# A change to a kernel

A Trainium2 kernel in raw Bass. Each change is traced through the code before it is run; then its result is given, and at the end why.

## The inputs

The reference program's inputs, by name, type and shape:

~~~text
x: float32 [1, 1024, 128]
ctx_1024: float32 [1, 6404, 128]
mask_BxSxS2_bk1: bool [1, 1024, 6404]
L0_xattn_Wq: float32 [128, 128]
L0_xattn_bq: float32 [128]
L0_xattn_Wk: float32 [128, 128]
L0_xattn_bk: float32 [128]
L0_xattn_Wv: float32 [128, 128]
L0_xattn_bv: float32 [128]
L0_xattn_Wo: float32 [128, 128]
L0_xattn_bo: float32 [128]
L0_ffn_gate_w: float32 [8, 128]
L0_ffn_w1: float32 [512, 8, 128]
L0_ffn_b1: float32 [8, 512]
L0_ffn_w2: float32 [128, 8, 512]
L0_ffn_b2: float32 [8, 128]
~~~

## The kernel

This version passes the check below. Parts that the changes do not touch are left out, as marked.

~~~python
import concourse.bass as bass
from concourse import mybir
from contextlib import ExitStack
F32 = mybir.dt.float32
BF16 = mybir.dt.bfloat16
U8 = mybir.dt.uint8
U16 = mybir.dt.uint16
I32 = mybir.dt.int32
ACT = mybir.ActivationFunctionType
ALU = mybir.AluOpType
AX = mybir.AxisListType
P = 128
S, D, H = 1024, 128, 16
HD = D // H
S2 = 6404
E, F = 8, 512
QT = S // P
FT = F // P
T = -(-S2 // P)
PAD = T * P - S2
KW = T * P
SCALE = float(HD) ** -0.5
BIG = 2.0 ** 100
# ... lines 24 to 29 stand in the diff
        def sb(name, shape, dt):
            return es.enter_context(nc.sbuf_tensor(name, shape, dt))
        def sem(name):
            return es.enter_context(nc.semaphore(name))
        kparts_dram = nc.dram_tensor("kparts_dram", (3, P, P), BF16, kind="Internal").ap()
        qparts_dram = nc.dram_tensor("qparts_dram", (3, P, S), BF16, kind="Internal").ap()
        mask_u8 = sb("mask_u8", [P, QT, KW], U8)
        ctx_sb = sb("ctx_sb", [P, T, D], F32)
        x_sb = sb("x_sb", [P, QT, D], F32)
        arenaA = sb("arenaA", [P, 4096], F32)
        arenaB = sb("arenaB", [P, 4, 1024], F32)
        qS = sb("qS", [P, H, S], BF16)
        arenaC = sb("arenaC", [P, 1664], F32)
        wT = sb("wT", [P, 4, D], F32)
# ... lines 44 to 46 left out
        w1T = sb("w1T", [P, E, FT, P], F32)
        w2T = sb("w2T", [P, E, FT, D], F32)
        brow = sb("brow", [1, 4, D], F32)
        ones = sb("ones", [P, 512], F32)
        ident = sb("ident", [P, P], F32)
        identb = sb("identb", [P, P], BF16)
        nbig = sb("nbig", [P, P], BF16)
        maskT = sb("maskT", [P, 2, S], BF16)
        stat = sb("stat", [P, 6, QT], F32)
        cbuf = sb("cbuf", [P, D], F32)
        cT = sb("cT", [P, P], F32)
        kres = sb("kres", [P, 2, P], F32)
        kparts = sb("kparts", [P, 3, P], BF16)
        knext = sb("knext", [P, H, P], BF16)
# ... lines 61 to 66 stand in the diff
        hot = sb("hot", [64, 64], F32)
        plan = sb("plan", [1, 72], I32)
        s2row = sb("s2row", [1, P], F32)
# ... lines 70 to 76 left out
        tmax = peak[:, 0:128].rearrange("p (h t) -> p h t", t=QT)
        rmax = peak[:, 768:896].rearrange("p (h t) -> p h t", t=QT)
        mres = peak[:, 128:384].rearrange("p (a k) -> p a k", a=2)
        mparts = peak[:, 384:576].bitcast(BF16).rearrange("p (c k) -> p c k", c=3)
        mpT = peak[:, 576:768].bitcast(BF16).rearrange("p (c k) -> p c k", c=3)
        xn = arenaA[:, 0:1024].rearrange("p (t d) -> p t d", d=D)
# ... lines 83 to 88 stand in the diff
        gate_raw = early[0:E, 1536:1664]
        b1_raw = early[0:E, 1664:2176]
# ... lines 91 to 97 stand in the diff
        x2 = after[:, 0:1024].rearrange("p (t d) -> p t d", d=D)
        xn2 = after[:, 1024:2048].rearrange("p (t d) -> p t d", d=D)
        x2T = after[:, 2048:3072]
        ctxq = after[:, 3072:4096].rearrange("p (t d) -> p t d", d=D)
        ctxqT = after[:, 4096:5120]
# ... lines 103 to 108 stand in the diff
        bank = es.enter_context(nc.psum_tensor("bank", [P, 8, 512], F32))
        maskT_ps = bank[:, 7, :].bitcast(BF16)
        b6 = bank[:, 6, :]
        names = ("x_in w_in row_in gate_in b1_in b2_in w1_in w2_in ctx_in ctxpad mask_in pad const ln "
                 "sqrt xnT_ps xT_sb q_ps q_sb qw qr qzero wt_ps wt_sb wtb_ps wtb_sb "
                 "and_ cs cs_ps cs_sb pl_ps pl_sb plan_ready act_ev pe_w acc0 "
# ... lines 115 to 122 stand in the diff
        def _(sp):
            sp.dma_start(x_sb[:, :, :], x.rearrange("a (p t) d -> p (a t) d", t=QT)).then_inc(s["x_in"], 16)
            for i, w in enumerate((Wq, Wk, Wv, Wo)):
# ... lines 126 to 131 stand in the diff
            sp.wait_ge(s["q_sb"], 4)
            sp.dma_start(qparts_dram.rearrange("c p q -> p c q"), qparts[:, :, :]).then_inc(s["qw"], 16)
            sp.wait_ge(s["qw"], 16)
            sp.wait_ge(s["qzero"], 1)
            for c in range(NC):
                sp.dma_start(qS[c * HD:(c + 1) * HD, :, :],
                             qparts_dram[c // 3, :, :].rearrange("(h d) q -> d h q", d=HD)).then_inc(s["qr"], 16)
            def key_rows(i, chain, written, read, copied):
                sp.wait_ge(chain, i * 4 + 4)
                sp.dma_start(kparts_dram.rearrange("c p k -> p c k"), kparts[:, :, :]).then_inc(written, 16)
                sp.wait_ge(written, i * 16 + 16)
                sp.sem_inc(s["sp_at"], 1)
                sp.wait_ge(copied, i + 1)
                for c in range(NC):
                    sp.dma_start(knext[c * HD:(c + 1) * HD, :, :],
                                 kparts_dram[c % 3, :, :].rearrange("(h d) k -> d h k", d=HD)).then_inc(read, 16)
# ... lines 148 to 171 stand in the diff
            nc.gpsimd.memset(ident[:, :], 0.0).then_inc(s["const"], 1)
            pool.wait_ge(s["const"], 1)
            nc.gpsimd.affine_select(out=ident[:, :], in_=ident[:, :], compare_op=ALU.not_equal, fill=1.0,
                                    base=0, pattern=[[-1, P]], channel_multiplier=1).then_inc(s["const"], 1)
            nc.gpsimd.memset(ones[:, :], 1.0).then_inc(s["const"], 1)
            nc.gpsimd.memset(s2row[:, :], float(S2)).then_inc(s["const"], 1)
            pool.wait_ge(s["const"], 4)
            nc.gpsimd.tensor_copy(identb[:, :], ident[:, :]).then_inc(s["const"], 1)
            nc.gpsimd.memset(nbig[:, :], 0.0).then_inc(s["const"], 1)
            nc.gpsimd.memset(tri[:, :], 1.0).then_inc(s["const"], 1)
            pool.wait_ge(s["const"], 7)
            nc.gpsimd.affine_select(out=nbig[:, :], in_=nbig[:, :], compare_op=ALU.not_equal, fill=-BIG,
                                    base=0, pattern=[[-1, P]], channel_multiplier=1).then_inc(s["const"], 1)
            nc.gpsimd.affine_select(out=tri[:, :], in_=tri[:, :], compare_op=ALU.is_gt, fill=0.0,
                                    base=0, pattern=[[1, 64]], channel_multiplier=-1).then_inc(s["const"], 1)
            nc.gpsimd.iota(iota_s[:, :], [[1, 64]], base=0, channel_multiplier=0,
                           allow_small_or_imprecise_dtypes=True).then_inc(s["const"], 1)
            nc.gpsimd.iota(iota_p[:, :], [[0, 1]], base=0, channel_multiplier=1,
                           allow_small_or_imprecise_dtypes=True).then_inc(s["const"], 1)
            nc.gpsimd.iota(iota_e[:, :], [[0, QT], [1, E]], base=0, channel_multiplier=0,
                           allow_small_or_imprecise_dtypes=True).then_inc(s["const"], 1)
            nc.gpsimd.memset(mask_u8[:, :, 0:PAD], 1).then_inc(s["pad"], 1)
            nc.gpsimd.memset(ctx_sb[:, 0, :], 0.0).then_inc(s["ctxpad"], 1)
            pool.wait_ge(s["ctxpad"], 1)
            pool.dma_start(ctx_sb[PAD:P, 0, :], ctx_in[0, 0:P - PAD, :]).then_inc(s["ctx_in"], 16)
            nc.gpsimd.memset(qS[64:P, :, :].bitcast(F32), 0.0).then_inc(s["qzero"], 1)
# ... lines 198 to 213 stand in the diff
                pool.wait_ge(ct, i + 1)
# ... lines 215 to 226 stand in the diff
            c = [0]
            def step(ins):
                c[0] += 1
                ins.then_inc(done, 1)
                dve.wait_ge(done, c[0])
            mean, var, root, inv, t1 = (stat[:, k, :] for k in range(5))
            step(nc.vector.tensor_reduce(mean, xin, axis=AX.X, op=ALU.add))
# ... lines 234 to 245 left out
        def parts3(dve, dst, src, res, chain, base):
            nc.vector.tensor_copy(dst[0], src).then_inc(chain, 1)
            dve.wait_ge(chain, base + 1)
            nc.vector.tensor_tensor(res[0], src, dst[0], ALU.subtract).then_inc(chain, 1)
            dve.wait_ge(chain, base + 2)
            nc.vector.tensor_copy(dst[1], res[0]).then_inc(chain, 1)
            dve.wait_ge(chain, base + 3)
            nc.vector.tensor_tensor(dst[2], res[0], dst[1], ALU.subtract).then_inc(chain, 1)
        @block.vector
        def _(dve):
            dve.wait_ge(s["x_in"], 16)
            layer_norm(dve, x_sb[:, :, :], xn, sq, s["ln"], s["sqrt"])
            for k in range(2):
                dve.wait_ge(s["xnT_ps"], k + 1)
                nc.vector.tensor_copy(xT[:, 512 * k:512 * k + 512], bank[:, k, :]).then_inc(s["xT_sb"], 1)
# ... lines 261 to 276 stand in the diff
                dve.wait_ge(s["and_"], c)
                nc.vector.tensor_tensor(av[:, :, 0:w], av[:, :, 0:w], av[:, :, w:2 * w], ALU.bitwise_and).then_inc(s["and_"], 1)
                c += 1
            dve.wait_ge(s["and_"], c)
            ab = and_acc[:, :].bitcast(U8).rearrange("p (t b) -> p t b", b=P)[:, :, 0:4]
            nc.vector.tensor_reduce(cnt4[:, :], ab, axis=AX.X, op=ALU.add).then_inc(s["pl_sb"], 1)
            dve.wait_ge(s["pl_ps"], 1)
            nc.vector.tensor_scalar(tcol[0:T, 0:1], b6[0:T, 0:1], 4.0 * P - 0.5, None, ALU.is_lt).then_inc(s["pl_sb"], 1)
            dve.wait_ge(s["pl_ps"], 2)
            nc.vector.tensor_copy(tcol[0:T, 1:2], b6[0:T, 1:2]).then_inc(s["pl_sb"], 1)
            dve.wait_ge(s["pl_sb"], 3)
# ... lines 288 to 295 stand in the diff
            dve.wait_ge(s["cs_ps"], 2)
            nc.vector.tensor_copy(vsrow[:, :], b6[0:1, 256:384]).then_inc(s["cs_sb"], 1)
# ... lines 298 to 341 stand in the diff
                key_parts(i, s["ct"], s["ctsb"], s["kv"], s["kch"])
            def key_copy(i):
                dve.wait_ge(s["kr"], i * 144 + 144)
                nc.vector.tensor_copy(kcur[:, :, :], knext[:, :, :]).then_inc(s["kc"], 1)
# ... lines 346 to 348 left out
            def value_copy():
                nc.vector.tensor_copy(vcur[:, :, 0:HD], b6[:, 2 * P:3 * P].rearrange("p (h d) -> p h d", d=HD)).then_inc(s["vc"], 1)
            def add(i, k):
                dve.wait_ge(s["pv"], i * 8 + k + 3)
                dve.wait_ge(s["ac"], i * 8 + k + 2)
# ... lines 354 to 360 stand in the diff
            value_copy()
            mask_copy(0)
            with dve.Fori(0, n) as i:
                for k in range(8):
                    if k >= 1:
                        add(i, k - 1)
# ... lines 367 to 370 left out
                    if k == 6:
                        dve.wait_ge(s["qk"], i * 16 + 16)
                        key_copy(i + 1)
                add(i, 7)
                value_copy()
            dve.wait_ge(s["ac"], n * 8 + 2)
            nc.vector.memset(stat[:, 5, :], 0.0).then_inc(s["fin_x"], 1)
            for hf in range(2):
# ... lines 379 to 385 stand in the diff
                if hf:
                    dve.wait_ge(s["u_dve"], 5)
                nc.vector.tensor_scalar(flag, U[:, :, HD], 0.0, None, ALU.is_equal).then_inc(s["u_dve"], 1)
                dve.wait_ge(s["u_dve"], c0 + 1)
                nc.vector.scalar_tensor_tensor(weight, flag, float(S2), U[:, :, HD], ALU.mult, ALU.add).then_inc(s["u_dve"], 1)
# ... lines 391 to 393 left out
                last.then_inc(s["u_dve"], 1)
                dve.wait_ge(s["u_dve"], c0 + 3)
                nc.vector.tensor_tensor(cq, tmp, U[:, :, 0:HD], ALU.add)
                nc.vector.reciprocal(inv, weight).then_inc(s["u_dve"], 1)
                dve.wait_ge(s["u_dve"], c0 + 4)
                nc.vector.tensor_tensor(cq, cq, over(inv), ALU.mult).then_inc(s["u_dve"], 1)
# ... lines 400 to 438 left out
            for k in range(2):
                dve.wait_ge(s["gT_ps"], k + 1)
                nc.vector.tensor_copy(epi_e[:, 512 * k:512 * k + 512], bank[0:E, k, :]).then_inc(s["gT_sb"], 1)
            dve.wait_ge(s["b2ps"], 1)
            nc.vector.tensor_tensor(x2, x2, bank[:, 2:4, :].rearrange("p a (t d) -> p (a t) d", d=D), ALU.add).then_inc(s["yacc"], 1)
            for e in range(E):
                for t in range(QT):
                    dve.wait_ge(s["yps"], e * QT + t + 1)
                    dve.wait_ge(s["yacc"], max(1, (e - 1) * QT + t + 2))
                    last = nc.vector.scalar_tensor_tensor(x2[:, t, :], bank[:, 6 + t % 2, 0:P], ge[9][:, t, e:e + 1], x2[:, t, :],
                                                          ALU.mult, ALU.add).then_inc(s["yacc"], 1)
        @block.scalar
        def _(act):
            act.wait_ge(s["ln"], 6)
            nc.scalar.activation(stat[:, 2, :], stat[:, 1, :], ACT.Sqrt).then_inc(s["sqrt"], 1)
            act.wait_ge(s["wt_ps"], 1)
            nc.scalar.activation(wT[:, :, :], bank[:, 4, :].rearrange("p (a b) -> p a b", a=4), ACT.Copy).then_inc(s["wt_sb"], 1)
# ... lines 456 to 465 stand in the diff
            with act.Fori(0, n) as i:
                for u in range(16):
                    act.wait_ge(s["qk"], i * 16 + u + 1)
# ... lines 469 to 476 stand in the diff
                for k in range(2 * FT):
                    c = e * 2 * FT + k
                    act.wait_ge(s["hps"], c + 1)
                    if e >= 2 and k == 0:
                        act.wait_ge(s["yps"], (e - 1) * QT)
                    nc.scalar.activation(hT[:, e % 2, k // 2, 512 * (k % 2):512 * (k % 2) + 512], bank[:, 4 + c % 2, :],
                                         ACT.Gelu_apprx_tanh, bias=b1T[:, k // 2, e:e + 1]).then_inc(s["hact"], 1)
        @block.tensor
        def _(pe):
            mm = nc.tensor.matmul
            pe.wait_ge(s["const"], 12)
# ... lines 488 to 498 left out
            for k in range(2):
                pe.wait_ge(s["xT_sb"], k + 1)
                mm(bank[:, 2 + k, :], wT[:, 0, :], xT[:, 512 * k:512 * k + 512], start=True, stop=False)
                last = mm(bank[:, 2 + k, :], brow[0:1, 0, :], ones[0:1, :], start=False, stop=True)
            last.then_inc(s["q_ps"], 1)
            pe.wait_ge(s["gate_in"], 16)
            pe.wait_ge(s["b1_in"], 16)
            last = nc.tensor.transpose(bank[:, 5, 0:E], gate_raw[:, :], ident[0:E, 0:E])
            for a in range(FT):
# ... lines 508 to 523 stand in the diff
            mm(b6[0:T, 1:2], tri[0:T, 0:T], tcol[0:T, 0:1], start=True, stop=True).then_inc(s["pl_ps"], 1)
# ... lines 525 to 530 stand in the diff
            mm(b6[0:1, 256:384], csT[:, :], wT[:, 2, :], start=True, stop=True).then_inc(s["cs_ps"], 1)
            pe.wait_ge(s["cs_sb"], 3)
            mm(b6[:, 384:512], ones[0:1, 0:P], vsrow[0:1, :], start=True, stop=False)
            mm(b6[:, 384:512], s2row[0:1, :], brow[0:1, 2, :], start=False, stop=True).then_inc(s["cs_ps"], 1)
            pe.wait_ge(s["cs_sb"], 4)
            pe.wait_ge(s["plan_ready"], 1)
            pe.wait_ge(s["pl_sb"], 5)
            n = pe.value_load(plan[0:1, 64:65], min_val=1, max_val=T)
            def project(i, cb, ct, ctsb, kv, values):
                pe.wait_ge(cb, i + 1)
                nc.tensor.transpose(b6[:, 0:P], cbuf[:, :], ident[:, :]).then_inc(ct, 1)
                pe.wait_ge(ctsb, i + 1)
                mm(b6[:, P:2 * P], wT[:, 1, :], cT[:, :], start=True, stop=False)
                last = mm(b6[:, P:2 * P], brow[0:1, 1, :], ones[0:1, 0:P], start=False, stop=True)
                if values:
                    mm(b6[:, 2 * P:3 * P], cT[:, :], wT[:, 2, :], start=True, stop=False)
# ... lines 547 to 578 stand in the diff
            def scores(i, u, ui, tile_of):
                pe.wait_ge(s["ex"], i * 16 + ui + 1)
                kk = u // 2
                for a in range(2):
# ... lines 583 to 585 left out
                    last = mm(o, kcur[:, h, :], qS[:, h, cols], start=False, stop=True)
                last.then_inc(s["qk"], 1)
            def mask_turn(i):
                pe.wait_ge(s["mb"], i + 1)
                for t in range(QT):
                    last = nc.tensor.transpose(maskT_ps[:, t * P:(t + 1) * P], mbf[:, t, :], identb[:, :])
# ... lines 592 to 598 stand in the diff
            scores(0, 1, 1, 0)
            with pe.Fori(0, n) as i:
                for k in range(8):
# ... lines 602 to 607 left out
                    pe.wait_ge(s["ac"], i * 8 + k + 1)
                    if k == 0:
                        pe.wait_ge(s["vc"], i + 1)
                    for j in range(4):
                        last = mm(bank[32 * j:32 * j + 32, 4 + k % 2, :], vcur[:, 4 * (k // 2) + j, :],
                                  arenaB[:, (2 * k + j // 2) % 4, 512 * (j % 2):512 * (j % 2) + 512], start=True, stop=True,
                                  tile_position=(0, 32 * j))
                    last.then_inc(s["pv"], 1)
                    if k == 1:
# ... lines 617 to 622 stand in the diff
                for t in range(4):
                    for gg in range(4):
                        q = (4 * hf + t) * P
                        last = nc.tensor.transpose(bank[:, 4 * hf + t, gg * P:(gg + 1) * P], accU[:, gg, q:q + P], ident[:, :])
                last.then_inc(s["u_ps"], 1)
            for t in range(QT):
                pe.wait_ge(s["u_dve"], 5 * (t // 4) + 5)
# ... lines 630 to 641 stand in the diff
                if t % 4 == 3:
                    last.then_inc(s["x2T_ps"], 1)
            pe.wait_ge(s["x2T_sb"], 2)
            for t in range(QT):
                last = mm(bank[:, 2, t * E:(t + 1) * E], x2T[:, t * P:(t + 1) * P], gateT[:, :], start=True, stop=True)
            last.then_inc(s["lg"], 1)
            def up(e):
                for k in range(2 * FT):
                    c = e * 2 * FT + k
                    if c >= 2:
                        pe.wait_ge(s["hact"], c - 1)
                    mm(bank[:, 4 + c % 2, :], w1T[:, e, k // 2, :], x2T[:, 512 * (k % 2):512 * (k % 2) + 512],
                       start=True, stop=True).then_inc(s["hps"], 1)
# ... lines 655 to 696 left out
~~~

## The check

Each version is built for the chip and then run in the instruction-level simulator with its race detector on. The run must end, and the outputs must be finite and agree with the reference within bounds. A version can fail by a data race, a semaphore race, a deadlock, NaN or inf, wrong values, a read of memory that it has not written, or a refusal by the build. The simulator fills memory that was never written with NaN and refuses most reads of bytes that still belong to an earlier tile. The race detector takes semaphore waits and drains, with what follows from them, as order. Queue order serves between TensorE's matmuls and transposes, except in the row-tile case below; on another engine it does not order a compute instruction's write after an earlier compute instruction's read, whatever the distance. It also counts as data races, when nothing orders them, two engines on one PSUM bank and 32-partition quadrant, reads included; two matmuls from different row tiles of one tiling mode into one bank and quadrant; and two Pool instructions in which different Q7 cores both read or both write the same 16 partitions, the cores being counted from each operand's start partition. A wait on an engine's compute instruction covers its earlier compute instructions. Most reads of SBUF or PSUM bytes last written under another tensor's name are refused, padding included.

## Change 1, to the kernel above

~~~diff
--- before.py
+++ after.py
@@ -24,6 +24,9 @@
 EPS = 1e-5
 GATE_STEPS = 18
 NC = 9
+CHUNKS = -(-T // 4)
+BOUND = 40.0
+CTX_CUTS = [(1, 12), (12, 24), (24, 36), (36, T)]
 SHIFT_ROW = 96
 def build(nc, x, ctx_in, mask, Wq, bq, Wk, bk, Wv, bv, Wo, bo, gate_w, w1, b1, w2, b2, out):
     with ExitStack() as es:
@@ -61,6 +64,9 @@
         vcur = sb("vcur", [P, H, 32], F32)
         cnt4 = sb("cnt4", [P, T], F32)
         tcol = sb("tcol", [64, 4], F32)
+        headsel = sb("headsel", [P, H], F32)
+        norms = sb("norms", [H, 24], F32)
+        bound = sb("bound", [1, 4], F32)
         tri = sb("tri", [64, 64], F32)
         iota_s = sb("iota_s", [64, 64], F32)
         iota_p = sb("iota_p", [64, 1], F32)
@@ -83,6 +89,7 @@
         sq = arenaA[:, 1024:2048].rearrange("p (t d) -> p t d", d=D)
         qres = [arenaA[:, 1024:2048]]
         qparts = arenaA[:, 2048:3584].bitcast(BF16).rearrange("p (c q) -> p c q", c=3)
+        ctx_cT = w2T[:, :, :, :].rearrange("p e a d -> p (e a d)")[:, 0:1024].rearrange("p (b k) -> p b k", b=2)
         early = w2T[:, :, :, :].rearrange("p e a d -> p (e a d)")
         xT = early[:, 0:1024]
         wraw = early[:, 1024:1536].rearrange("p (a d) -> p a d", a=4)
@@ -91,7 +98,7 @@
         and_acc = arenaC[:, 0:KW // 4].bitcast(I32)
         kcur = arenaC[:, 0:1024].bitcast(BF16).rearrange("p (h k) -> p h k", h=H)
         mbf = arenaC[:, 1024:1536].bitcast(BF16).rearrange("p (t k) -> p t k", t=QT)
-        w2raw = arenaA[:, :].rearrange("p (e f) -> p e f", e=E)
+        w2raw = qS[:, 0:8, :].rearrange("p h q -> p (h q)").bitcast(F32).rearrange("p (e f) -> p e f", e=E)
         accU = arenaA[:, :].rearrange("p (g q) -> p g q", g=4)
         w1raw = arenaB[:, :, :].rearrange("p a (e d) -> p a e d", e=E)
         after = ctx_sb[:, :, :].rearrange("p t d -> p (t d)")
@@ -103,6 +110,7 @@
         sq2 = after[:, 5120:6144].rearrange("p (t d) -> p t d", d=D)
         g = after[:, 5120:5888].rearrange("p (a b) -> p a b", a=12)
         epi_e = after[0:E, 3072:4096]
+        squares = early[:, 2176:3200].rearrange("p (b k) -> p b k", b=2)
         hT = mask_u8[:, :, :].rearrange("p t k -> p (t k)").bitcast(F32)[:, 0:8192].rearrange(
             "p (b t q) -> p b t q", b=2, t=FT)
         maskw = mask_u8[:, :, :].bitcast(I32)
@@ -115,8 +123,9 @@
                  "m_cb m_ct m_ctsb m_kv m_kch m_kw m_kr m_kc m_mb m_qk m_red m_max m_fin m_finT m_finsb shift "
                  "cb ct ctsb kv kch kw kr kc vc mb mt mc qk ex pv ac "
                  "u_ps u_dve cq_ps cq_sb at_ps x2s ln2 sqrt2 x2T_ps x2T_sb lg gt gtexp gT_ps gT_sb "
-                 "hps hact yps yacc b2ps moe outs kinit vinit fin_x sp_at pool_at").split()
+                 "hps hact yps yacc b2ps moe outs kinit vinit fin_x sp_at pool_at dve_at pe_at hs qn_ps qn kn_ps kn bd bd_ps bd_sqrt bd_row kones sqr cc_ps cc_sb kk_ps qk_end").split()
         s = {n: sem(n) for n in names}
+        ctx_in_s = [sem(f"ctx_in{k}") for k in range(len(CTX_CUTS))]
         mask_in = [sem(f"mask_in{t}") for t in range(QT)]
         block = es.enter_context(nc.Block())
         @block.sync
@@ -126,6 +135,9 @@
                 sp.dma_start(wraw[:, i, :], w).then_inc(s["w_in"], 16)
             for i, b in enumerate((bq, bk, bv, bo)):
                 sp.dma_start(brow[0:1, i, :], b.rearrange("(a n) -> a n", a=1)).then_inc(s["row_in"], 16)
+            c = ctx_in[0, P - PAD:S2, :].rearrange("(t p) d -> p t d", p=P)
+            for k, (t0, t1) in enumerate(CTX_CUTS):
+                sp.dma_start(ctx_sb[:, t0:t1, :], c[:, t0 - 1:t1 - 1, :]).then_inc(ctx_in_s[k], 16)
             m = mask.rearrange("a (p t) k -> p (a t) k", t=QT)
             for t in range(QT):
                 sp.dma_start(mask_u8[:, t, PAD:KW], m[:, t, :]).then_inc(mask_in[t], 16)
@@ -148,24 +160,30 @@
             sp.wait_ge(s["plan_ready"], 1)
             n = sp.value_load(plan[0:1, 64:65], min_val=1, max_val=T)
             sp.wait_ge(s["kinit"], 1)
-            with sp.Fori(0, n + 1) as i:
-                key_rows(i, s["m_kch"], s["m_kw"], s["m_kr"], s["m_kc"])
-            sp.wait_ge(s["m_kr"], n * 144 + 144)
-            sp.sem_inc(s["sp_at"], 1)
-            for c in range(3):
-                sp.wait_ge(s["m_finsb"], 1)
-                sp.dma_start(qS[SHIFT_ROW + c:SHIFT_ROW + c + 1, :, :].rearrange("a h (t q) -> a (h t) q", q=P),
-                             mpT[:, c, :]).then_inc(s["shift"], 16)
+            general = sp.value_load(plan[0:1, 65:66], min_val=0, max_val=1)
+            with sp.If(general):
+                with sp.Fori(0, n + 1) as i:
+                    key_rows(i, s["m_kch"], s["m_kw"], s["m_kr"], s["m_kc"])
+                sp.wait_ge(s["m_kr"], n * 144 + 144)
+                sp.sem_inc(s["sp_at"], 1)
+                for c in range(3):
+                    sp.wait_ge(s["m_finsb"], 1)
+                    sp.dma_start(qS[SHIFT_ROW + 1 + c:SHIFT_ROW + 2 + c, :, :].rearrange("a h (t q) -> a (h t) q", q=P),
+                                 mpT[:, c, :]).then_inc(s["shift"], 16)
             with sp.Fori(0, n + 1) as i:
                 key_rows(i, s["kch"], s["kw"], s["kr"], s["kc"])
+            sp.wait_ge(s["ac"], n * 8 + 2)
+            sp.sem_inc(s["sp_at"], 1)
+            sp.wait_ge(s["vc"], n + 1)
+            sp.sem_inc(s["sp_at"], 1)
+            sp.wait_ge(s["qk_end"], 1)
+            sp.dma_start(w1raw, w1.rearrange("(a p) e d -> p a e d", p=P)).then_inc(s["w1_in"], 16)
+            sp.dma_start(w2raw, w2).then_inc(s["w2_in"], 16)
             sp.wait_ge(s["yacc"], E * QT + 1)
             sp.dma_start(out.rearrange("a (p t) d -> p (a t) d", t=QT), x2).then_inc(s["outs"], 16)
             sp.wait_ge(s["outs"], 16)
         @block.gpsimd
         def _(pool):
-            pool.dma_start(ctx_sb[:, 1:T, :], ctx_in[0, S2 - (T - 1) * P:S2, :].rearrange("(t p) d -> p t d", p=P)
-                           ).then_inc(s["ctx_in"], 16)
-            pool.dma_start(w1raw, w1.rearrange("(a p) e d -> p a e d", p=P)).then_inc(s["w1_in"], 16)
             pool.dma_start(gate_raw[:, :], gate_w).then_inc(s["gate_in"], 16)
             pool.dma_start(b1_raw[:, :], b1).then_inc(s["b1_in"], 16)
             pool.dma_start(b2_sb[:, :], b2).then_inc(s["b2_in"], 16)
@@ -198,16 +216,14 @@
             pool.wait_ge(s["qzero"], 1)
             nc.gpsimd.memset(knext[64:P, :, :].bitcast(F32), 0.0).then_inc(s["qzero"], 1)
             pool.wait_ge(s["qzero"], 2)
-            nc.gpsimd.memset(knext[SHIFT_ROW:SHIFT_ROW + 3, :, :], 1.0).then_inc(s["kinit"], 1)
-            pool.wait_ge(s["kinit"], 1)
+            nc.gpsimd.memset(knext[SHIFT_ROW:SHIFT_ROW + 4, :, :], 1.0).then_inc(s["kones"], 1)
+            pool.wait_ge(s["kones"], 1)
+            nc.gpsimd.memset(qS[SHIFT_ROW:SHIFT_ROW + 1, :, :], 1.0).then_inc(s["qzero"], 1)
+            pool.wait_ge(s["qzero"], 3)
             nc.gpsimd.memset(vcur[:, :, :], 0.0).then_inc(s["qzero"], 1)
-            pool.wait_ge(s["qzero"], 3)
+            pool.wait_ge(s["qzero"], 4)
             nc.gpsimd.memset(vcur[:, :, HD:HD + 1], 1.0).then_inc(s["vinit"], 1)
-            pool.wait_ge(s["wtb_sb"], 8)
-            pool.wait_ge(s["qw"], 16)
-            pool.dma_start(w2raw, w2.rearrange("d e f -> d e f")).then_inc(s["w2_in"], 16)
             pool.wait_ge(s["plan_ready"], 1)
-            pool.wait_ge(s["ctx_in"], 32)
             n = pool.value_load(plan[0:1, 64:65], min_val=1, max_val=T)
             def tile_in(i, cb, ct, mb, mask_used, per_tile):
                 tile = pool.value_load(plan[0:1, bass.ds(i, 1)], min_val=0, max_val=T - 1)
@@ -215,12 +231,14 @@
                 nc.gpsimd.tensor_copy(cbuf[:, :], ctx_sb[:, bass.ds(tile, 1), :].rearrange("p a d -> p (a d)")).then_inc(cb, 1)
                 pool.wait_ge(mask_used, i * per_tile + 1)
                 nc.gpsimd.tensor_copy(mbf[:, :, :], mask_u8[:, :, bass.ds(tile * P, P)]).then_inc(mb, 1)
-            with pool.Fori(0, n + 1) as i:
-                tile_in(i, s["m_cb"], s["m_ct"], s["m_mb"], s["m_qk"], 16)
-            pool.wait_ge(s["m_ct"], n + 2)
-            pool.sem_inc(s["pool_at"], 1)
-            pool.wait_ge(s["m_mb"], n + 1)
-            pool.sem_inc(s["pool_at"], 1)
+            general = pool.value_load(plan[0:1, 65:66], min_val=0, max_val=1)
+            with pool.If(general):
+                with pool.Fori(0, n + 1) as i:
+                    tile_in(i, s["m_cb"], s["m_ct"], s["m_mb"], s["m_qk"], 16)
+                pool.wait_ge(s["m_ct"], n + 2)
+                pool.sem_inc(s["pool_at"], 1)
+                pool.wait_ge(s["m_mb"], n + 1)
+                pool.sem_inc(s["pool_at"], 1)
             with pool.Fori(0, n + 1) as i:
                 tile_in(i, s["cb"], s["ct"], s["mb"], s["mt"], 1)
         def layer_norm(dve, xin, xout, scratch, done, sqrt_done):
@@ -261,16 +279,30 @@
             dve.wait_ge(s["q_ps"], 1)
             qp = bank[:, 2:4, :].rearrange("p a b -> p (a b)")
             parts3(dve, [qparts[:, k, :] for k in range(3)], qp, [qres[0]], s["q_sb"], 0)
+            dve.wait_ge(s["const"], 12)
+            nc.vector.tensor_reduce(headsel[:, :], ident[:, :].rearrange("p (h d) -> p h d", d=HD), axis=AX.X, op=ALU.add).then_inc(s["hs"], 1)
+            dve.wait_ge(s["qn_ps"], 1)
+            nc.vector.tensor_reduce(norms[:, 16:18], bank[0:H, 6:8, :], axis=AX.X, op=ALU.max).then_inc(s["qn"], 1)
+            def key_norms(c):
+                dve.wait_ge(s["kn_ps"], c + 1)
+                nc.vector.tensor_reduce(norms[:, c:c + 1], bank[0:H, 2 + c % 2, 0:min(512, KW - 512 * c)], axis=AX.X, op=ALU.max).then_inc(s["kn"], 1)
             dve.wait_ge(s["pad"], 1)
             dve.wait_ge(mask_in[0], 16)
             for t in range(1, QT):
                 dve.wait_ge(mask_in[t], 16)
                 if t > 1:
                     dve.wait_ge(s["and_"], t - 1)
+                for k in range(2 * t - 2, 2 * t if t < QT - 1 else CHUNKS):
+                    key_norms(k)
                 nc.vector.tensor_tensor(and_acc[:, :], maskw[:, 0, :] if t == 1 else and_acc[:, :], maskw[:, t, :],
                                         ALU.bitwise_and).then_inc(s["and_"], 1)
             c = QT - 1
             w = P // 4
+            dve.wait_ge(s["kn"], CHUNKS)
+            nc.vector.tensor_reduce(norms[:, 18:19], norms[:, 0:CHUNKS], axis=AX.X, op=ALU.max).then_inc(s["bd"], 1)
+            nc.vector.tensor_reduce(norms[:, 19:20], norms[:, 16:18], axis=AX.X, op=ALU.max).then_inc(s["bd"], 1)
+            dve.wait_ge(s["bd"], 2)
+            nc.vector.tensor_tensor(norms[:, 20:21], norms[:, 18:19], norms[:, 19:20], ALU.mult).then_inc(s["bd"], 1)
             av = and_acc[:, :].rearrange("p (t w) -> p t w", w=w)
             while w > 1:
                 w //= 2
@@ -288,8 +320,14 @@
             nc.vector.tensor_scalar(hot[0:T, :], iota_s[0:T, :], tcol[0:T, 1:2], tcol[0:T, 0:1], ALU.is_equal, ALU.mult).then_inc(s["pl_sb"], 1)
             dve.wait_ge(s["pl_ps"], 3)
             nc.vector.tensor_copy(plan[0:1, 0:64], b6[0:1, 64:128]).then_inc(s["pl_sb"], 1)
-            nc.vector.tensor_scalar(plan[0:1, 64:65], b6[0:1, 128:129], 1.0, None, ALU.max).then_inc(s["plan_ready"], 1)
-            dve.wait_ge(s["ctx_in"], 32)
+            nc.vector.tensor_scalar(plan[0:1, 64:65], b6[0:1, 128:129], 1.0, None, ALU.max).then_inc(s["pl_sb"], 1)
+            dve.wait_ge(s["bd_ps"], 1)
+            nc.vector.tensor_reduce(bound[:, 0:1], b6[0:1, 144:160], axis=AX.X, op=ALU.max).then_inc(s["bd"], 1)
+            dve.wait_ge(s["bd_sqrt"], 1)
+            nc.vector.tensor_scalar(bound[:, 2:3], bound[:, 1:2], BOUND / SCALE, None, ALU.is_le).then_inc(s["bd"], 1)
+            dve.wait_ge(s["bd"], 5)
+            nc.vector.tensor_scalar(plan[0:1, 65:66], bound[:, 2:3], -1.0, 1.0, ALU.mult, ALU.add).then_inc(s["bd"], 1)
+            nc.vector.scalar_tensor_tensor(bound[:, 3:4], bound[:, 1:2], -1.0, bound[:, 2:3], ALU.mult, ALU.mult).then_inc(s["plan_ready"], 1)
             nc.vector.tensor_reduce(csum[:, :], ctx_sb[:, :, :].rearrange("p t d -> p d t"), axis=AX.X, op=ALU.add).then_inc(s["cs_sb"], 1)
             dve.wait_ge(s["cs_ps"], 1)
             nc.vector.tensor_copy(csT[:, :], b6[:, 200:201]).then_inc(s["cs_sb"], 1)
@@ -298,44 +336,50 @@
             dve.wait_ge(s["cs_ps"], 3)
             nc.vector.tensor_copy(vsumB[:, :], b6[:, 384:512]).then_inc(s["cs_sb"], 1)
             dve.wait_ge(s["plan_ready"], 1)
+            dve.wait_ge(s["bd_row"], 1)
+            dve.wait_ge(s["kones"], 1)
+            nc.vector.tensor_copy(knext[SHIFT_ROW:SHIFT_ROW + 1, :, :].rearrange("p h k -> p (h k)"), bank[SHIFT_ROW:SHIFT_ROW + 1, 7, 0:1].broadcast_to([1, H * P])).then_inc(s["kinit"], 1)
             n = dve.value_load(plan[0:1, 64:65], min_val=1, max_val=T)
-            nc.vector.memset(rmax[:, :, :], -4.0 * BIG).then_inc(s["m_max"], 1)
             def key_parts(i, ct, ctsb, kv, kch):
                 dve.wait_ge(ct, i + 2)
                 nc.vector.tensor_copy(cT[:, :], b6[:, 0:P]).then_inc(ctsb, 1)
                 dve.wait_ge(kv, i + 1)
                 parts3(dve, [kparts[:, k, :] for k in range(3)], b6[:, P:2 * P], [kres[:, 0, :]], kch, i * 4)
-            dve.sem_inc(s["m_kc"], 1)
-            dve.sem_inc(s["m_red"], 2)
-            def key_parts_max(i):
-                key_parts(i, s["m_ct"], s["m_ctsb"], s["m_kv"], s["m_kch"])
-            key_parts_max(0)
-            with dve.Fori(0, n) as i:
-                dve.wait_ge(s["m_kr"], i * 144 + 144)
-                dve.wait_ge(s["m_qk"], i * 16 + 1)
-                nc.vector.tensor_copy(kcur[:, :, :], knext[:, :, :]).then_inc(s["m_kc"], 1)
-                for u in range(16):
-                    t, hh = u // 2, u % 2
-                    dve.wait_ge(s["m_qk"], i * 16 + u + 2)
-                    if u == 0:
-                        dve.wait_ge(s["m_max"], i + 1)
-                    nc.vector.tensor_reduce(tmax[:, 8 * hh:8 * hh + 8, t], bank[:, 2 * hh:2 * hh + 2, :].rearrange("p a (h k) -> p (a h) k", k=P),
-                                            axis=AX.X, op=ALU.max).then_inc(s["m_red"], 1)
-                    if u == 3:
-                        dve.wait_ge(s["m_kw"], i * 16 + 16)
-                        key_parts_max(i + 1)
-                dve.wait_ge(s["m_red"], i * 16 + 18)
-                nc.vector.tensor_tensor(rmax[:, :, :], rmax[:, :, :], tmax[:, :, :], ALU.max).then_inc(s["m_max"], 1)
-            dve.wait_ge(s["m_max"], n + 1)
-            m2 = rmax[:, :, :].rearrange("p h t -> p (h t)")
-            nc.vector.tensor_scalar(mres[:, 0, :], m2, -BIG / 4, -1.0, ALU.max, ALU.mult).then_inc(s["m_fin"], 1)
-            dve.wait_ge(s["m_fin"], 1)
-            parts3(dve, [mparts[:, k, :] for k in range(3)], mres[:, 0, :], [mres[:, 1, :]], s["m_fin"], 1)
-            dve.wait_ge(s["m_finT"], 1)
-            nc.vector.tensor_copy(mpT[:, :, :], bank[:, 0, 0:192].bitcast(BF16).rearrange("p (c q) -> p c q", c=3)).then_inc(s["m_finsb"], 1)
-            dve.wait_ge(s["m_kr"], n * 144 + 144)
-            dve.wait_ge(s["shift"], 48)
-            dve.wait_ge(s["wtb_ps"], 16)
+            general = dve.value_load(plan[0:1, 65:66], min_val=0, max_val=1)
+            with dve.If(general):
+                nc.vector.memset(rmax[:, :, :], -4.0 * BIG).then_inc(s["m_max"], 1)
+                dve.sem_inc(s["m_kc"], 1)
+                dve.sem_inc(s["m_red"], 2)
+                def key_parts_max(i):
+                    key_parts(i, s["m_ct"], s["m_ctsb"], s["m_kv"], s["m_kch"])
+                key_parts_max(0)
+                with dve.Fori(0, n) as i:
+                    dve.wait_ge(s["m_kr"], i * 144 + 144)
+                    dve.wait_ge(s["m_qk"], i * 16 + 1)
+                    nc.vector.tensor_copy(kcur[:, :, :], knext[:, :, :]).then_inc(s["m_kc"], 1)
+                    for u in range(16):
+                        t, hh = u // 2, u % 2
+                        dve.wait_ge(s["m_qk"], i * 16 + u + 2)
+                        if u == 0:
+                            dve.wait_ge(s["m_max"], i + 1)
+                        nc.vector.tensor_reduce(tmax[:, 8 * hh:8 * hh + 8, t], bank[:, 2 * hh:2 * hh + 2, :].rearrange("p a (h k) -> p (a h) k", k=P),
+                                                axis=AX.X, op=ALU.max).then_inc(s["m_red"], 1)
+                        if u == 3:
+                            dve.wait_ge(s["m_kw"], i * 16 + 16)
+                            key_parts_max(i + 1)
+                    dve.wait_ge(s["m_red"], i * 16 + 18)
+                    nc.vector.tensor_tensor(rmax[:, :, :], rmax[:, :, :], tmax[:, :, :], ALU.max).then_inc(s["m_max"], 1)
+                dve.wait_ge(s["m_max"], n + 1)
+                m2 = rmax[:, :, :].rearrange("p h t -> p (h t)")
+                nc.vector.tensor_scalar(mres[:, 0, :], m2, -BIG / 4, -1.0, ALU.max, ALU.mult).then_inc(s["m_fin"], 1)
+                dve.wait_ge(s["m_fin"], 1)
+                parts3(dve, [mparts[:, k, :] for k in range(3)], mres[:, 0, :], [mres[:, 1, :]], s["m_fin"], 1)
+                dve.wait_ge(s["m_finT"], 1)
+                nc.vector.tensor_copy(mpT[:, :, :], bank[:, 0, 0:192].bitcast(BF16).rearrange("p (c q) -> p c q", c=3)).then_inc(s["m_finsb"], 1)
+                dve.wait_ge(s["m_kr"], n * 144 + 144)
+                dve.wait_ge(s["shift"], 48)
+                dve.wait_ge(s["m_kw"], n * 16 + 16)
+                dve.sem_inc(s["dve_at"], 1)
             nc.vector.memset(arenaA[:, :], 0.0).then_inc(s["ac"], 1)
             dve.sem_inc(s["kc"], 1)
             def parts(i):
@@ -354,7 +398,6 @@
                 a = accU[:, k // 2, 512 * (k % 2):512 * (k % 2) + 512]
                 nc.vector.tensor_tensor(a, bank[:, 4 + k % 2, :], a, ALU.add).then_inc(s["ac"], 1)
             dve.sem_inc(s["ac"], 1)
-            dve.wait_ge(s["m_kw"], n * 16 + 16)
             parts(0)
             key_copy(0)
             dve.wait_ge(s["vinit"], 1)
@@ -379,7 +422,7 @@
                 dve.wait_ge(s["u_ps"], hf + 1)
                 U = bank[:, 4 * hf:4 * hf + 4, :].rearrange("p t (k c) -> p (t k) c", c=32)
                 c0 = 5 * hf
-                flag, weight, inv, tmp = (arenaB[:, 2 + (k == 3), 64 * (k % 3):64 * (k % 3) + (512 if k == 3 else 64)] for k in range(4))
+                flag, weight, inv, tmp = (after[:, 5120 + 64 * k:5120 + 64 * k + (512 if k == 3 else 64)] for k in range(4))
                 cq = ctxq[:, 4 * hf:4 * hf + 4, :].rearrange("p t (h c) -> p (t h) c", c=HD)
                 tmp = tmp.rearrange("p (k c) -> p k c", c=HD)
                 over = lambda a: a.rearrange("p (k a) -> p k a", a=1).broadcast_to([P, 64, HD])
@@ -456,10 +499,24 @@
             act.wait_ge(s["wt_ps"], 2)
             nc.scalar.activation(gateT[:, :], bank[:, 5, 0:E], ACT.Copy).then_inc(s["wt_sb"], 1)
             nc.scalar.activation(b1T[:, :, :], bank[:, 5, 64:64 + FT * E].rearrange("p (a e) -> p a e", a=FT), ACT.Copy).then_inc(s["wt_sb"], 1)
-            for k in range(16):
-                act.wait_ge(s["wtb_ps"], k + 1)
-                dst = w1T[:, k % 8, :, :] if k < 8 else w2T[:, k - 8, :, :]
-                nc.scalar.activation(dst, bank[:, 4 + k % 2, :].rearrange("p (a b) -> p a b", a=FT), ACT.Copy).then_inc(s["wtb_sb"], 1)
+            act.wait_ge(s["q_sb"], 2)
+            for k in range(2):
+                nc.scalar.activation(squares[:, k, :], bank[:, 2 + k, :], ACT.Square).then_inc(s["sqr"], 1)
+            for c in range(CHUNKS + 1):
+                if c < CHUNKS:
+                    w = min(512, KW - 512 * c)
+                    act.wait_ge(s["cc_ps"], c + 1)
+                    nc.scalar.activation(ctx_cT[:, c % 2, 0:w], bank[:, c % 2, 0:w], ACT.Copy).then_inc(s["cc_sb"], 1)
+                if c >= 1:
+                    w = min(512, KW - 512 * (c - 1))
+                    act.wait_ge(s["kk_ps"], c)
+                    if c < 3:
+                        act.wait_ge(s["qn_ps"], 1)
+                    else:
+                        act.wait_ge(s["kn_ps"], c - 2)
+                    nc.scalar.activation(squares[:, (c - 1) % 2, 0:w], bank[:, 6 + (c - 1) % 2, 0:w], ACT.Square).then_inc(s["sqr"], 1)
+            act.wait_ge(s["bd"], 4)
+            nc.scalar.activation(bound[:, 1:2], bound[:, 0:1], ACT.Sqrt, scale=1.01).then_inc(s["bd_sqrt"], 1)
             act.wait_ge(s["plan_ready"], 1)
             n = act.value_load(plan[0:1, 64:65], min_val=1, max_val=T)
             act.sem_inc(s["ex"], 2)
@@ -469,8 +526,13 @@
                     act.wait_ge(s["pv"], i * 8 + u // 2 + 1)
                     nc.scalar.activation(arenaB[:, u % 4, :], bank[:, 2 * (u % 2):2 * (u % 2) + 2, :].rearrange("p a b -> p (a b)"),
                                          ACT.Exp, scale=SCALE).then_inc(s["ex"], 1)
-            act.wait_ge(s["ln2"], 6)
-            nc.scalar.activation(stat[:, 2, :], stat[:, 1, :], ACT.Sqrt).then_inc(s["sqrt2"], 1)
+            for k in range(16):
+                act.wait_ge(s["wtb_ps"], k + 1)
+                dst = w1T[:, k % 8, :, :] if k < 8 else w2T[:, k - 8, :, :]
+                nc.scalar.activation(dst, bank[:, 6 + k % 2, :].rearrange("p (a b) -> p a b", a=FT), ACT.Copy).then_inc(s["wtb_sb"], 1)
+                if k == 7:
+                    act.wait_ge(s["ln2"], 6)
+                    nc.scalar.activation(stat[:, 2, :], stat[:, 1, :], ACT.Sqrt).then_inc(s["sqrt2"], 1)
             act.wait_ge(s["gt"], 2)
             nc.scalar.activation(g[:, 1, :], g[:, 0, :], ACT.Exp).then_inc(s["gtexp"], 1)
             for e in range(E):
@@ -508,16 +570,39 @@
                 last = nc.tensor.transpose(bank[:, 5, 64 + a * E:64 + (a + 1) * E], b1_raw[:, a * P:(a + 1) * P], ident[0:E, 0:E])
             last.then_inc(s["wt_ps"], 1)
             pe.wait_ge(s["wt_sb"], 3)
-            pe.wait_ge(s["w1_in"], 16)
-            for k in range(16):
-                if k >= 2:
-                    pe.wait_ge(s["wtb_sb"], k - 1)
-                if k == 8:
-                    pe.wait_ge(s["w2_in"], 16)
-                for a in range(FT):
-                    src = w1raw[:, a, k, :] if k < 8 else w2raw[:, k - 8, a * P:(a + 1) * P]
-                    last = nc.tensor.transpose(bank[:, 4 + k % 2, a * P:(a + 1) * P], src, ident[:, :])
-                last.then_inc(s["wtb_ps"], 1)
+            pe.wait_ge(s["hs"], 1)
+            for k in range(2):
+                pe.wait_ge(s["sqr"], k + 1)
+                last = mm(bank[0:H, 6 + k, :], headsel[:, :], squares[:, k, :], start=True, stop=True)
+            last.then_inc(s["qn_ps"], 1)
+            pe.wait_ge(s["qn"], 1)
+            pe.wait_ge(s["q_sb"], 4)
+            pe.wait_ge(s["ctx_in"], 16)
+            cuts = {t0: k for k, (t0, _) in enumerate(CTX_CUTS)}
+            for c in range(CHUNKS + 2):
+                if c < CHUNKS:
+                    tiles = range(4 * c, min(4 * c + 4, T))
+                    if c >= 2:
+                        pe.wait_ge(s["cc_sb"], c - 1)
+                    for t in tiles:
+                        if t in cuts:
+                            pe.wait_ge(ctx_in_s[cuts[t]], 16)
+                        last = nc.tensor.transpose(bank[:, c % 2, (t - 4 * c) * P:(t - 4 * c + 1) * P], ctx_sb[:, t, :], ident[:, :])
+                    last.then_inc(s["cc_ps"], 1)
+                if 1 <= c <= CHUNKS:
+                    w = min(512, KW - 512 * (c - 1))
+                    pe.wait_ge(s["cc_sb"], c)
+                    if c >= 3:
+                        pe.wait_ge(s["sqr"], c)
+                    mm(bank[:, 6 + (c - 1) % 2, 0:w], wT[:, 1, :], ctx_cT[:, (c - 1) % 2, 0:w], start=True, stop=False)
+                    mm(bank[:, 6 + (c - 1) % 2, 0:w], brow[0:1, 1, :], ones[0:1, 0:w], start=False, stop=True).then_inc(s["kk_ps"], 1)
+                if c >= 2:
+                    w = min(512, KW - 512 * (c - 2))
+                    pe.wait_ge(s["sqr"], c + 1)
+                    if c >= 4:
+                        pe.wait_ge(s["kn"], c - 3)
+                    mm(bank[0:H, 2 + (c - 2) % 2, 0:w], headsel[:, :], squares[:, (c - 2) % 2, 0:w], start=True, stop=True).then_inc(s["kn_ps"], 1)
+            pe.wait_ge(s["sqr"], CHUNKS + 2)
             pe.wait_ge(s["pl_sb"], 1)
             mm(b6[0:T, 0:1], cnt4[:, :], ones[:, 0:1], start=True, stop=True).then_inc(s["pl_ps"], 1)
             pe.wait_ge(s["pl_sb"], 2)
@@ -525,6 +610,10 @@
             pe.wait_ge(s["pl_sb"], 4)
             mm(b6[0:1, 64:128], iota_p[0:T, :], hot[0:T, :], start=True, stop=True)
             mm(b6[0:1, 128:129], tcol[0:T, 0:1], ones[0:T, 0:1], start=True, stop=True).then_inc(s["pl_ps"], 1)
+            pe.wait_ge(s["bd"], 3)
+            mm(b6[0:1, 144:160], norms[:, 20:21], ident[0:H, 0:H], start=True, stop=True).then_inc(s["bd_ps"], 1)
+            pe.wait_ge(s["plan_ready"], 1)
+            mm(bank[:, 7, 0:1], ones[0:1, 0:P], bound[0:1, 3:4], start=True, stop=True).then_inc(s["bd_row"], 1)
             pe.wait_ge(s["cs_sb"], 1)
             mm(b6[:, 200:201], csum[:, :], ones[:, 0:1], start=True, stop=True).then_inc(s["cs_ps"], 1)
             pe.wait_ge(s["cs_sb"], 2)
@@ -547,32 +636,36 @@
                     last = mm(b6[:, 2 * P:3 * P], ones[0:1, 0:P], brow[0:1, 2, :], start=False, stop=True)
                 last.then_inc(kv, 1)
             pe.wait_ge(s["qr"], 16 * NC)
-            pe.wait_ge(s["qzero"], 1)
-            pe.sem_inc(s["m_ct"], 1)
-            pe.sem_inc(s["m_qk"], 1)
-            project(0, s["m_cb"], s["m_ct"], s["m_ctsb"], s["m_kv"], False)
-            with pe.Fori(0, n) as i:
-                pe.wait_ge(s["m_kc"], i + 2)
-                pe.wait_ge(s["m_mb"], i + 1)
-                for u in range(16):
-                    t, hh = u // 2, u % 2
-                    pe.wait_ge(s["m_red"], i * 16 + u + 1)
-                    for a in range(2):
-                        o = bank[:, 2 * hh + a, :]
-                        mm(o, nbig[:, :], mbf[:, t, :].rearrange("p (a k) -> p a k", a=1).broadcast_to([P, 4, P]), start=True, stop=False)
-                        for b in range(4):
-                            h = 8 * hh + 4 * a + b
-                            last = mm(o[:, b * P:(b + 1) * P], qS[:, h, t * P:(t + 1) * P], kcur[:, h, :], start=False, stop=(b == 3))
-                    last.then_inc(s["m_qk"], 1)
-                    if u == 3:
-                        pe.wait_ge(s["m_kch"], i * 4 + 4)
-                        project(i + 1, s["m_cb"], s["m_ct"], s["m_ctsb"], s["m_kv"], False)
-            pe.wait_ge(s["m_fin"], 5)
-            pt = bank[:, 0, 0:192].bitcast(BF16)
-            for c in range(3):
-                last = nc.tensor.transpose(pt[:, c * P:(c + 1) * P], mparts[:, c, :], identb[:, :])
-            last.then_inc(s["m_finT"], 1)
-            pe.wait_ge(s["m_kch"], n * 4 + 4)
+            pe.wait_ge(s["qzero"], 4)
+            general = pe.value_load(plan[0:1, 65:66], min_val=0, max_val=1)
+            with pe.If(general):
+                pe.sem_inc(s["m_ct"], 1)
+                pe.sem_inc(s["m_qk"], 1)
+                project(0, s["m_cb"], s["m_ct"], s["m_ctsb"], s["m_kv"], False)
+                with pe.Fori(0, n) as i:
+                    pe.wait_ge(s["m_kc"], i + 2)
+                    pe.wait_ge(s["m_mb"], i + 1)
+                    for u in range(16):
+                        t, hh = u // 2, u % 2
+                        pe.wait_ge(s["m_red"], i * 16 + u + 1)
+                        for a in range(2):
+                            o = bank[:, 2 * hh + a, :]
+                            mm(o, nbig[:, :], mbf[:, t, :].rearrange("p (a k) -> p a k", a=1).broadcast_to([P, 4, P]), start=True, stop=False)
+                            for b in range(4):
+                                h = 8 * hh + 4 * a + b
+                                last = mm(o[:, b * P:(b + 1) * P], qS[:, h, t * P:(t + 1) * P], kcur[:, h, :], start=False, stop=(b == 3))
+                        last.then_inc(s["m_qk"], 1)
+                        if u == 3:
+                            pe.wait_ge(s["m_kch"], i * 4 + 4)
+                            project(i + 1, s["m_cb"], s["m_ct"], s["m_ctsb"], s["m_kv"], False)
+                pe.wait_ge(s["m_fin"], 5)
+                pt = bank[:, 0, 0:192].bitcast(BF16)
+                for c in range(3):
+                    last = nc.tensor.transpose(pt[:, c * P:(c + 1) * P], mparts[:, c, :], identb[:, :])
+                last.then_inc(s["m_finT"], 1)
+                pe.wait_ge(s["m_kch"], n * 4 + 4)
+                pe.wait_ge(s["shift"], 48)
+                pe.sem_inc(s["pe_at"], 1)
             pe.sem_inc(s["ct"], 1)
             pe.sem_inc(s["pv"], 2)
             pe.sem_inc(s["mt"], 1)
@@ -592,7 +685,6 @@
                 last.then_inc(s["mt"], 1)
             project(0, s["cb"], s["ct"], s["ctsb"], s["kv"], True)
             mask_turn(0)
-            pe.wait_ge(s["shift"], 48)
             pe.wait_ge(s["kc"], 2)
             pe.wait_ge(s["mc"], 1)
             scores(0, 0, 0, 0)
@@ -617,6 +709,7 @@
                         pe.wait_ge(s["kch"], i * 4 + 4)
                         project(i + 1, s["cb"], s["ct"], s["ctsb"], s["kv"], True)
                         mask_turn(i + 1)
+            nc.tensor.matmul(b6[0:1, 508:509], ones[0:1, 0:1], ones[0:1, 0:1], start=True, stop=True).then_inc(s["qk_end"], 1)
             pe.wait_ge(s["ac"], n * 8 + 2)
             pe.wait_ge(s["vc"], n + 1)
             for hf in range(2):
@@ -630,12 +723,26 @@
                 last = nc.tensor.transpose(bank[:, t // 4, (t % 4) * P:(t % 4 + 1) * P], ctxq[:, t, :], ident[:, :])
                 if t % 4 == 3:
                     last.then_inc(s["cq_ps"], 1)
+            def expert_weights():
+                pe.wait_ge(s["w1_in"], 16)
+                for k in range(16):
+                    if k >= 2:
+                        pe.wait_ge(s["wtb_sb"], k - 1)
+                    if k == 0:
+                        pe.wait_ge(s["u_dve"], 10)
+                    if k == 8:
+                        pe.wait_ge(s["w2_in"], 16)
+                    for a in range(FT):
+                        src = w1raw[:, a, k, :] if k < 8 else w2raw[:, k - 8, a * P:(a + 1) * P]
+                        last = nc.tensor.transpose(bank[:, 6 + k % 2, a * P:(a + 1) * P], src, ident[:, :])
+                    last.then_inc(s["wtb_ps"], 1)
             for t in range(QT):
                 pe.wait_ge(s["cq_sb"], t // 4 + 1)
                 o = bank[:, 2 + t // 4, (t % 4) * P:(t % 4 + 1) * P]
                 mm(o, ctxqT[:, t * P:(t + 1) * P], wT[:, 3, :], start=True, stop=False)
                 last = mm(o, ones[0:1, 0:P], brow[0:1, 3, :], start=False, stop=True)
             last.then_inc(s["at_ps"], 1)
+            expert_weights()
             pe.wait_ge(s["ln2"], 12)
             for t in range(QT):
                 last = nc.tensor.transpose(bank[:, t // 4, (t % 4) * P:(t % 4 + 1) * P], xn2[:, t, :], ident[:, :])
~~~

### Trace

1. The diff in order.
- Constants: CHUNKS, BOUND, CTX_CUTS. T=51, PAD=124, KW=6528, CHUNKS=13.
- Buffers: headsel, norms, bound. Views: ctx_cT (w2T 0:1024), squares (w2T 2176:3200), w2raw moved to qS.
- Semaphores: bd, bd_ps, kn, sqr, cc_*, kk_ps and others, plus four ctx_in_s.
- SP: context load in four cuts, general pass under If, late w1/w2 loads.
- Pool: old loads removed, shift rows now four, one ones-row in qS, If.
- DVE: headsel, q and key norms, bound, plan[65], knext row 96, If; flag scratch moved to `after`.
- ACT: squares, chunk copies, Sqrt; expert weight copies moved late, banks 6/7.
- PE: norm pipeline on banks 0-3, 6, 7; bound matmuls in b6 and bank 7; If; qk_end; expert_weights late.

2. Context cuts. The source `ctx_in[0, P - PAD:S2, :]` starts at row 4 and has 6400 rows, 50 tiles. Cuts 1:12, 12:24, 24:36, 36:51 read source tiles 0:50. Tile 0 is zeroed, then rows 124:128 arrive with ctx_in=16. PE waits `ctx_in` 16 and each ctx_in_s at t=1, 12, 24, 36. The DVE csum read lost its `ctx_in` 32 wait, but DVE has waited `kn_ps` 13, which follows every transposing PE wait. Pool reads after plan_ready, later still on the same chain. Closed.

3. Norms of q. ACT reads banks 2/3 after `q_sb` 2. The DVE operations reading the source are the first two of parts3; the other two read only SBUF. PE writes bank[0:16, 6:8] after sqr 1 and 2 and hs 1. DVE reduces both after `qn_ps` 1, and PE waits `qn` 1 before reusing them. Closed.

4. Key pipeline, PE trips.
- c=0: tiles 0-3 to bank 0, cc_ps 1. The earlier xT copy out of bank 0 was waited through xT_sb.
- c=1: chunk 1 to bank 1; kk of chunk 0 to bank 6 after cc_sb 1.
- c=2: cc_sb 1 frees bank 0; kk of chunk 1 to bank 7; norm of chunk 0 after sqr 3 into bank 2, whose q readers ended by q_sb 4 and sqr 2.
- c=6: cc_sb 5 frees bank 0 (chunk 4); sqr 6 says chunk 3 is squared, freeing bank 7 for chunk 5; kn 3 says chunk 2 is reduced, freeing bank 2 for chunk 4.
- c=12: tiles 48-50, width 384. c=14: norm of chunk 12, sqr 15, kn 11.

The final `pe.wait_ge(s["sqr"], CHUNKS + 2)` is 15, matching 2+13 increments.

5. Do ACT's buffers get overwritten early? ctx_cT[c%2] for chunk c is written after cc_ps c+1. PE issued the kk matmul of chunk c-2 earlier, and the Trainium skill's tensor engine page says MATMULs start and complete in program order, so the wait covers it. xT shares those bytes, and its last matmul is earlier too. squares[(c-1)%2] waits qn_ps for c=1,2, then kn_ps c-2, which is the norm of chunk c-3. Closed.

6. DVE placement of key_norms: t=1 takes 0,1; t=6 takes 10,11; t=7 takes range(12,13). That is 13 increments, equal to `kn` CHUNKS. Apart from `kn_ps`, which PE gives for each chunk before it waits for that chunk's `kn`, DVE waits between them only on mask loads and its own and_, neither needing further PE progress. No cycle.

7. Values of `bd` on DVE. norms 18 gives 1, norms 19 gives 2. After `dve.wait_ge(s["bd"], 2)` the product into norms 20 gives 3. This all stands before the `while w > 1` loop and hence before `pl_sb` 1. The reduction to bound[:,0:1] gives 4, bound[:,2:3] 5, plan[65] 6. The DVE wait for 5 precedes plan[65], and ACT's Sqrt waits 4. Each count is reached.

8. PSUM bank 6 around the plan. PE issues, in printed adjacent lines:
- `pe.wait_ge(s["pl_sb"], 4)`
- `mm(b6[0:1, 64:128], iota_p...)`
- `mm(b6[0:1, 128:129], ...).then_inc(s["pl_ps"], 1)`, giving pl_ps 3
- `pe.wait_ge(s["bd"], 3)`
- `mm(b6[0:1, 144:160], norms[:, 20:21], ...)`, giving bd_ps 1

DVE after `dve.wait_ge(s["pl_ps"], 3)`:
- `tensor_copy(plan[0:1, 64... ` of the plan row, `plan[0:1, 0:64], b6[0:1, 64:128]`, giving pl_sb 5
- `tensor_scalar(plan[0:1, 64:65], b6[0:1, 128:129], ...)`, giving pl_sb 6
- `dve.wait_ge(s["bd_ps"], 1)`, then the read of b6[0:1, 144:160]

Question: what keeps the bound matmul off bank 6 while DVE reads the plan? The only wait is bd 3. By step 7, bd 3 fires before pl_sb 1, and PE has already waited pl_sb 4, so the wait is satisfied when reached. Nothing makes PE wait pl_sb 5 or 6 there. The reverse direction is no help: DVE starts the plan copies on pl_ps 3, which the earlier matmul fires, not on bd_ps 1. DVE waits bd_ps only after both reads. So the 144:160 write and the 64:128 and 128:129 reads are unordered.

9. Do disjoint columns excuse it? b6 is bank 6, and both accesses sit on partition 0, quadrant 0. The Trainium skill's PSUM page says TensorE write against a VectorE read on one bank and quadrant raises a collision even at disjoint columns. The check counts this as a data race as well. Before the change the next b6 matmul waited cs_sb 1, whose DVE producer is after the plan reads, and that was the closure. The inserted matmul comes ahead of it. This fault is reached on every run, whether or not the general branch is taken.

10. Correction to the quotation in step 8: the first DVE line is `nc.vector.tensor_copy(plan[0:1, 0:64], b6[0:1, 64:128])`; the finding is unchanged.

11. Remaining places. Bank 7: PE writes after plan_ready, DVE reads partition 96 after bd_row. knext row 96 is written after kones, and kinit gates SP's knext use. qS row 96 is ordered by qzero 4 at PE. If bodies contain matching pairs: PE waits shift 48 and SP issues three loads of 16. The late w1 load waits ac n*8+2 and qk_end, so pv matmuls have finished with arenaB. The w2 load into qS also follows qk_end. Expert transposes to banks 6/7 start after u_dve 10. No earlier fault appears in these. The three new buffers add 176 bytes per partition.

12. Ranking: the one established fault is the unordered PE write against DVE plan reads in bank 6, quadrant 0. It needs no particular branch, and no deadlock or illegal operand was found before it. The forecast is a data race by PSUM bank conflict.

Verdict before the run: it fails with a data race (chance of passing: 5 in 100).

### Result

The version failed with a data race.

~~~text
PsumBankConflict: PSUM bank conflict (core 0): DVE READ(bank) and the earlier PE WRITE(bank) both use PSUM bank 6, partitions 0-31, and nothing orders them: the earlier instruction is PE instruction #118 and engine DVE is only synchronized with PE instructions through #117.
Prior Instruction I-1649 :  PE Matmult wait:S[bd]>=3 out=[dt.float32@bank_set+3216:[[4096, 1], [1, 16]]] in=[dt.float32@ident_set:[[128, 16], [1, 16]], dt.float32@norms_set+20:[[24, 16], [1, 1]]] start_tensor_calc=True stop_tensor_calc=True tile_size=(32, 32) tile_position=(0, 0)  update:S[bd_ps]++1
Current Instruction I-465 : DVE TensorCopy wait:S[pl_ps]>=3 out=[dt.int32@plan_set:[[72, 1], [1, 64]]] in=[dt.float32@bank_set+3136:[[4096, 1], [1, 64]]]  update:S[pl_sb]++1
~~~

## Trying a fix

Step 8 found it: PE #118, waiting `bd` 3, writes b6+144 (bank+3216) while DVE I-465 reads b6+64 (bank+3136). PE needs `pl_sb` 6. `qk_end` likewise lacks `vc` n+1 before bank 6; with the general pass skipped, the arenaA memset lacks `qw` 16.

~~~diff
--- before.py
+++ after.py
@@ -381,4 +381,5 @@
                 dve.wait_ge(s["m_kw"], n * 16 + 16)
                 dve.sem_inc(s["dve_at"], 1)
+            dve.wait_ge(s["qw"], 16)
             nc.vector.memset(arenaA[:, :], 0.0).then_inc(s["ac"], 1)
             dve.sem_inc(s["kc"], 1)
@@ -612,4 +613,5 @@
             mm(b6[0:1, 128:129], tcol[0:T, 0:1], ones[0:T, 0:1], start=True, stop=True).then_inc(s["pl_ps"], 1)
             pe.wait_ge(s["bd"], 3)
+            pe.wait_ge(s["pl_sb"], 6)
             mm(b6[0:1, 144:160], norms[:, 20:21], ident[0:H, 0:H], start=True, stop=True).then_inc(s["bd_ps"], 1)
             pe.wait_ge(s["plan_ready"], 1)
@@ -710,7 +712,7 @@
                         project(i + 1, s["cb"], s["ct"], s["ctsb"], s["kv"], True)
                         mask_turn(i + 1)
-            nc.tensor.matmul(b6[0:1, 508:509], ones[0:1, 0:1], ones[0:1, 0:1], start=True, stop=True).then_inc(s["qk_end"], 1)
             pe.wait_ge(s["ac"], n * 8 + 2)
             pe.wait_ge(s["vc"], n + 1)
+            nc.tensor.matmul(b6[0:1, 508:509], ones[0:1, 0:1], ones[0:1, 0:1], start=True, stop=True).then_inc(s["qk_end"], 1)
             for hf in range(2):
                 for t in range(4):
~~~

Both plan reads precede `pl_sb` 6, which needs only `pl_ps` 3, so no cycle forms. The last `value_copy` gives `vc` n+1 without needing `qk_end`; SP merely starts its loads later. `qw` 16 follows `q_sb` 4, already produced, and protects the DMA's read of qparts from the memset. The counts match. The main risk is a further fault on the skipped branch or in a left-out epilogue line, which the early stop hid. Chance of passing: 77 in 100.

The patched version passed the check.

The pass confirms that `pl_sb` 6 orders the reported pair. The patch cures the fault; what it gives up is the bound matmul's overlap with the plan reads. The `qk_end` and `qw` hunks were not tested alone. Moving `qk_end` gives up little, since SP waits the same `ac` and `vc` counts anyway. The check does not show which branch ran. The patched version was not run on a chip. PE's later wait for `pl_sb` 5 is now redundant.

## Why change 1 failed

The deciding rule is bank × quadrant, disjoint columns included, as the check's text and the Trainium skill's PSUM page state. That page reports a collision error and mostly wrong data for the reader when the two overlap, so a chip can be harmed too (not run).

The trace in hindsight. The forecast was right. Step 8 decided it by testing bd 3 against pl_sb 1 and pl_sb 4, and step 9 closed the disjoint-columns escape. Step 10 mends the quote in step 8.

Step 11 was brief and missed a conflict of the same form. As the change had it, the matmul into `b6[0:1, 508:509]` had no wait that ordered it against the last `value_copy()` reading b6. The patched version issues it after `vc` n+1.

The steps also did not ask what the skipped general pass had ordered. DVE's wait for `m_kr` had put the arenaA memset after SP's DMA that reads qparts. With the pass skipped, no printed wait does so, and the patched version waits `qw` 16.

The first run stopped before either place, and the patched version's pass does not show that either would have failed alone.

To carry over. When a matmul is inserted into a PSUM bank between another engine's reads and the next guarded write, check that a wait ahead of it, directly or through a chain of waits, covers the last of those reads; an increment carried by that read itself is enough. Disjoint columns in the same bank and quadrant give no protection. When waits move under a branch, check what they ordered for the code after it.
